# A change to a kernel

A Trainium2 kernel in Tile for eight cores. Each change is traced through the code before it is run; then its result is given, and at the end why.

## The inputs

From the reference program:

~~~python
kernel_name = 'mk_xattn_ffn_d1_seqx_r4_8b3185'
~~~

The reference program's inputs, by name, type and shape, before any split over the cores:

~~~text
x: bfloat16 [4, 512, 512]
ctx_512: bfloat16 [4, 512, 128]
L0_xattn_q_norm_w: bfloat16 [512]
L0_xattn_k_norm_w: bfloat16 [128]
L0_xattn_w_out: bfloat16 [512, 512]
L0_ffn_w_router: bfloat16 [512, 128]
L0_ffn_w_gate: bfloat16 [512, 2048]
L0_ffn_w_up: bfloat16 [512, 2048]
L0_ffn_w_down: bfloat16 [256, 512]
L0_ffn_amplitudes: bfloat16 [128, 8, 2]
L0_ffn_expert_scale: bfloat16 [128]
L0_ffn_shared_w_gate: bfloat16 [512, 512]
L0_ffn_shared_w_up: bfloat16 [512, 512]
L0_ffn_shared_w_down: bfloat16 [512, 512]
~~~

## The kernel

This version passes the check below.

~~~python
from contextlib import ExitStack
import ml_dtypes
import numpy as np
import concourse.bass as bass
from concourse import mybir
from concourse.libnrt import PhysicalAddress, logical_to_physical_core_id
from concourse.replica_groups import get_dma_mask_from_physical
BF = mybir.dt.bfloat16
F32 = mybir.dt.float32
ALU = mybir.AluOpType
ACT = mybir.ActivationFunctionType
P = 128
GROUP = [list(range(8))]
E = mybir.EngineType
BOUND2 = 75.0**2
ARRIVAL = (0, 2, 1, 3)
def input_shard_spec():
    return {
        "x": (("core_a", "core_b"), None, None),
        "ctx_512": (("core_a", "core_b"), None, None),
    }
def _tables():
    inv = 1.0 / 10000.0 ** (np.arange(0, 32, 2, dtype=np.float32) / 32.0)
    f = np.outer(np.arange(512, dtype=np.float32), inv)
    cos = np.concatenate([np.cos(f), np.cos(f)], -1)
    sin = np.concatenate([-np.sin(f), np.sin(f)], -1)
    q = np.zeros((2, P, 321), np.float32)
    i = np.arange(64)
    for h in range(2):
        for j in range(2):
            t = 2 * (128 * j + np.arange(P)) + h
            q[h, :, j * 64 : j * 64 + 32] = cos[t]
            q[h, :, j * 64 + 32 : j * 64 + 64] = sin[t]
        q[h, :, 256] = 2 * np.arange(P) + h
        q[h, :, 257:321] = 2 * i[None, :] + h >= np.arange(P)[:, None]
        q[h, :, 128:192] = np.where(2 * i[None, :] + h >= np.arange(P)[:, None], 0.0, -1e30)
    k = np.zeros((P, 256 + 128), np.float32)
    for kt in range(4):
        t = 128 * kt + np.arange(P)
        k[:, kt * 64 : kt * 64 + 32] = cos[t]
        k[:, kt * 64 + 32 : kt * 64 + 64] = sin[t]
    k[:, 256:] = np.eye(P)
    return q.astype(ml_dtypes.bfloat16), k.astype(ml_dtypes.bfloat16)
def kernel(tc, ins, outs):
    nc = tc.nc
    V, S, G, T, SP = nc.vector, nc.scalar, nc.gpsimd, nc.tensor, nc.sync
    out = outs[0]
    qt_np, kt_np = _tables()
    qtab = nc.inline_tensor(qt_np, name="qtab")
    ktab = nc.inline_tensor(kt_np, name="ktab")
    itab = nc.inline_tensor(np.tile(np.arange(256, dtype=np.float32), (P, 1)).astype(ml_dtypes.bfloat16), name="itab")
    pid = SP.partition_id()
    par = pid & 1
    with (
        tc.tile_pool(name="const", bufs=1) as cst,
        tc.tile_pool(name="w", bufs=1) as wp,
        tc.tile_pool(name="work", bufs=2) as wk,
        tc.tile_pool(name="ps", bufs=2, space=bass.MemoryType.PSUM) as pp,
    ):
        ctx = cst.tile([P, 4, P], BF, name="ctx")
        S.dma_start(out=ctx[:], in_=ins["ctx_512"][0].rearrange("(k p) c -> p k c", p=P))
        wkn = cst.tile([P, P], BF, name="wkn")
        S.dma_start(out=wkn[:], in_=ins["L0_xattn_k_norm_w"][:].unsqueeze(0).to_broadcast([P, P]))
        kc = cst.tile([P, 384], BF, name="kc")
        S.dma_start(out=kc[:], in_=ktab[:, :])
        wq = cst.tile([P, 512], BF, name="wq")
        S.dma_start(out=wq[:], in_=ins["L0_xattn_q_norm_w"][:].unsqueeze(0).to_broadcast([P, 512]))
        x = cst.tile([P, 2, 512], BF, name="x")
        xv = ins["x"][0].rearrange("(j p two) c -> two p j c", two=2, p=P)
        for j in range(2):
            SP.dma_start(out=x[:, j], in_=xv[bass.ds(par, 1)].squeeze(0)[:, j])
        qc = cst.tile([P, 321], BF, name="qc")
        SP.dma_start(out=qc[:], in_=qtab[bass.ds(par, 1)].squeeze(0))
        wr = wp.tile([P, 4, P], BF, name="wr")
        SP.dma_start(out=wr[:], in_=ins["L0_ffn_w_router"].rearrange("(a p) c -> p a c", p=P))
        wo = wp.tile([P, 4, 512], BF, name="wo")
        SP.dma_start(out=wo[:], in_=ins["L0_xattn_w_out"].rearrange("(a p) c -> p a c", p=P))
        amp = cst.tile([P, 16], BF, name="amp")
        G.dma_start(out=amp[:], in_=ins["L0_ffn_amplitudes"].rearrange("e k t -> e (k t)"))
        esc = cst.tile([P, 1], BF, name="esc")
        G.dma_start(out=esc[:], in_=ins["L0_ffn_expert_scale"][:].unsqueeze(1))
        def wload(name, lo, hi, tname):
            t = wp.tile([P, 4, hi - lo], BF, name=tname)
            SP.dma_start(out=t[:], in_=ins[name].rearrange("(a p) c -> p a c", p=P)[:, :, lo:hi])
            return t
        sg = wload("L0_ffn_shared_w_gate", 0, 512, "sg")
        su = wload("L0_ffn_shared_w_up", 0, 512, "su")
        wg, wu = [], []
        for f in range(4):
            wg.append(wload("L0_ffn_w_gate", f * 512, f * 512 + 512, f"wg{f}"))
            wu.append(wload("L0_ffn_w_up", f * 512, f * 512 + 512, f"wu{f}"))
        sd = wp.tile([P, 4, 512], BF, name="sd")
        SP.dma_start(out=sd[:], in_=ins["L0_ffn_shared_w_down"].rearrange("(a p) c -> p a c", p=P))
        wd = wp.tile([P, 2, 512], BF, name="wd")
        SP.dma_start(out=wd[:], in_=ins["L0_ffn_w_down"].rearrange("(a p) c -> p a c", p=P))
        iot = cst.tile([P, 256], BF, name="iot")
        SP.dma_start(out=iot[:], in_=itab[:, :])
        ident = kc[:, 256:384]
        nhalf = cst.tile([P, 4], F32, name="nhalf")
        V.memset(nhalf[:], -0.5)
        va = cst.tile([P, 4, 4, 33], BF, name="va")
        V.memset(va[:, :, :, 32:33], 1.0)
        warm = cst.tile([P, 512], BF, name="warm")
        V.memset(warm[:], 0.0)
        ph = [cst.tile([P, 2, 4, P], BF, name=f"ph{i}") for i in range(2)]
        phv = [t[:].rearrange("p a n q -> p (a n) q") for t in ph]
        for t in phv:
            V.memset(t[:, :, 0:64], 0.0)
        kss = cst.tile([P, 4], F32, name="kss")
        junk = wk.tile([P, 512], BF, name="junk")
        rk = cst.tile([P, 4], F32, name="rk")
        kw = wk.tile([P, 4, 4, 32], BF, name="kw")
        kr = cst.tile([P, 4, P], BF, name="kr")
        kT = cst.tile([P, 512], BF, name="kT")
        kcos = kc[:, 0:256].rearrange("p (k s d) -> p k s d", k=4, s=2)
        kn2 = cst.tile([P, 4], F32, name="kn2")
        junk2 = wk.tile([P, 512], BF, name="junk2")
        def rope(src, dst, cos, sin, tag, eng=V):
            a, b = src.shape[1], src.shape[2]
            t1 = wk.tile([P, a, b, 32], BF, name=f"r1{tag}")
            t2 = wk.tile([P, a, b, 32], BF, name=f"r2{tag}")
            V.tensor_tensor(t1[:], src[:], cos.unsqueeze(2).to_broadcast([P, a, b, 32]), ALU.mult)
            yield
            eng.tensor_tensor(t2[:, :, :, 0:16], src[:, :, :, 16:32], sin[:, :, 0:16].unsqueeze(2).to_broadcast([P, a, b, 16]), ALU.mult)
            eng.tensor_tensor(t2[:, :, :, 16:32], src[:, :, :, 0:16], sin[:, :, 16:32].unsqueeze(2).to_broadcast([P, a, b, 16]), ALU.mult)
            yield
            if a == 1:
                t1v, t2v = (t[:].rearrange("p a (g n) d -> p (a g) n d", g=4) for t in (t1, t2))
            else:
                t1v, t2v = t1[:], t2[:]
            eng.tensor_tensor(dst, t1v, t2v, ALU.add)
        def key_rope():
            V.tensor_tensor(kw[:].rearrange("p a b c -> p a (b c)"), ctx[:], wkn[:].unsqueeze(1).to_broadcast([P, 4, P]), ALU.mult)
            for kt in range(4):
                S.activation(junk[:, kt * P : kt * P + P], ctx[:, kt, :], ACT.Square, scale=P**-0.5, accum_out=kss[:, kt : kt + 1])
            ropes = rope(kw, kr[:].rearrange("p a (b c) -> p a b c", b=4), kcos[:, :, 0, :], kcos[:, :, 1, :], "k", G)
            next(ropes)
            next(ropes)
            for kt in range(4):
                S.activation(junk2[:, 0:P], kw[:, kt].rearrange("p b c -> p (b c)"), ACT.Square, accum_out=kn2[:, kt : kt + 1])
            yield
            for _ in ropes:
                pass
            kps = pp.tile([P, 512], BF, name="kps", tag="f", bufs=4)
            for kt in range(4):
                T.transpose(kps[:, kt * P : kt * P + P], kr[:, kt, :], ident)
            S.copy(kT[:], kps[:])
            yield
        def key_scale():
            V.tensor_scalar(kss[:], kss[:], 1e-5, 32.0, ALU.add, ALU.mult)
            G.tensor_tensor(rk[:], kss[:], nhalf[:], ALU.pow)
        rqs = cst.tile([P, 2], F32, name="rqs")
        qn2 = cst.tile([P, 2], F32, name="qn2")
        qsq = cst.tile([P, 2, 512], BF, name="qsq")
        junk3 = wk.tile([P, 512], BF, name="junk3")
        qws = []
        qT = [cst.tile([P, 4, P], BF, name=f"qT{j}") for j in range(2)]
        def query(j):
            st = wk.tile([P, 6], F32, name="st")
            mv = wk.tile([P, 2], F32, name="mv")
            V.bn_stats(st[:], x[:, j, :])
            V.bn_aggr(mv[:], st[:])
            rq = rqs[:, j : j + 1]
            vv = wk.tile([P, 1], F32, name="vv")
            V.tensor_scalar(vv[:], mv[:, 1:2], 1.0 + 1e-5, 1e-10, ALU.mult, ALU.add)
            G.tensor_tensor(rq, vv[:], nhalf[:, 0:1], ALU.pow)
            yield
            qw = wk.tile([P, 1, 16, 32], BF, name="qw")
            qws.append(qw)
            V.scalar_tensor_tensor(qw[:].rearrange("p a b c -> p (a b c)"), x[:, j, :], mv[:, 0:1], wq[:], ALU.subtract, ALU.mult)
            yield
            qr = wk.tile([P, 4, 4, 32], BF, name="qr")
            qtb = qc[:, j * 64 : j * 64 + 64].rearrange("p (a s d) -> p a s d", a=1, s=2)
            ropes = rope(qw, qr[:].rearrange("p n g d -> p g n d"), qtb[:, :, 0, :], qtb[:, :, 1, :], "q")
            next(ropes)
            next(ropes)
            dg = wk.tile([P, P], BF, name="dg")
            V.tensor_scalar(dg[:], ident, rq, None, ALU.mult)
            for _ in ropes:
                pass
            yield
            qps = pp.tile([P, 512], F32, name="qps", tag="f", bufs=4)
            for n in range(4):
                T.matmul(qps[:, n * P : n * P + P], lhsT=qr[:, n].rearrange("p g d -> p (g d)"), rhs=dg[:], start=True, stop=True)
            yield
            (S.copy if j == 0 else V.tensor_copy)(qT[j][:].rearrange("p a b -> p (a b)"), qps[:])
            yield
        def query_square(j):
            qw = qws[j][:].rearrange("p a b c -> p (a b c)")
            G.tensor_tensor(qsq[:, j, :], qw, qw, ALU.mult)
        def query_norm(j):
            V.tensor_scalar(junk3[:], qsq[:, j, :], rqs[:, j : j + 1], 0.0, ALU.mult, ALU.add, accum_out=qn2[:, j : j + 1])
        mask = qc[:, 128:256]
        def fill(n):
            wps = pp.tile([P, 512], F32, name="wps", tag="f", bufs=4)
            for _ in range(n):
                T.matmul(wps[:], lhsT=warm[:, 0:P], rhs=warm[:], start=True, stop=True)
        def causal():
            sp = sps.tile([P, 2, 512], F32, name="sp", tag="s")
            for gi in range(2):
                T.matmul(sp[:, gi, :], lhsT=ident, rhs=mask.unsqueeze(1).to_broadcast([P, 4, P]), start=True, stop=False)
            return sp
        def products(j, kt, gp, sp=None):
            first = sp is None
            if first:
                sp = sps.tile([P, 2, 512], F32, name="sp", tag="s")
            for gi in range(2):
                r = slice(64 * gp + 32 * gi, 64 * gp + 32 * gi + 32)
                T.matmul(sp[:, gi, :], lhsT=kT[r, kt * P : kt * P + P], rhs=qT[j][r, :, :], start=first, stop=True)
            return sp
        def half_products(j, gp, preset):
            kt = 2 * j + 1
            sp = sps.tile([P, 2, 512], F32, name="sp", tag="s")
            if preset:
                for gi in range(2):
                    T.matmul(sp[:, gi, 0:256], lhsT=ident, rhs=mask[:, 0:64].unsqueeze(1).to_broadcast([P, 4, 64]), start=True, stop=False)
            for gi in range(2):
                r = slice(64 * gp + 32 * gi, 64 * gp + 32 * gi + 32)
                T.matmul(sp[:, gi, 0:256], lhsT=kT[r, kt * P : kt * P + P], rhs=qT[j][r, :, 64:P], start=not preset, stop=True)
            return sp
        def exps(kt, sp):
            pt = wk.tile([P, 2, 4, P], BF, name="pt", bufs=6)
            S.activation(pt[:].rearrange("p a n q -> p (a n q)"), sp[:].rearrange("p a c -> p (a c)"), ACT.Exp, scale=rk[:, kt : kt + 1])
            return pt
        def half_exps(j, gp, sp):
            S.activation(
                ph[gp][:, :, :, 64:P],
                sp[:, :, 0:256].rearrange("p a (n q) -> p a n q", n=4),
                ACT.Exp,
                scale=rk[:, 2 * j + 1 : 2 * j + 2],
            )
        def hide(pv):
            V.tensor_tensor(pv, pv, qc[:, 257:321].unsqueeze(1).to_broadcast([P, pv.shape[1], 64]), ALU.mult)
        def av_tiles():
            return [pp.tile([P, 8, 33], F32, name="av", tag="f", bufs=4) for _ in range(2)]
        def values(j, kt, gp, pt, av):
            half = kt == 2 * j + 1
            for gi in range(2):
                for n in range(4):
                    T.matmul(
                        av[gp][:, gi * 4 + n, :],
                        lhsT=ph[gp][:, gi, n, :] if half else pt[:, gi, n, :],
                        rhs=va[:, kt, 2 * gp + gi, :],
                        start=(kt == 0 and gi == 0 and n == 0),
                        stop=(half and gi == 1 and n == 3),
                        skip_group_check=True,
                    )
        def normalised(gp, av, ao, at):
            rec = wk.tile([P, 8], F32, name="rec")
            V.reciprocal(rec[:], av[gp][:, :, 32])
            V.tensor_tensor(
                ao[:, at : at + 256].rearrange("p (h d) -> p h d", h=8),
                av[gp][:, :, 0:32],
                rec[:].unsqueeze(2).to_broadcast([P, 8, 32]),
                ALU.mult,
            )
        def transposed(src, nblk, name, eng=None, at=0, between=None):
            tp = pp.tile([P, 512], BF, name="tp", tag="f", bufs=4)
            for b in range(nblk):
                if between and 2 * b == nblk:
                    between()
                T.transpose(tp[:, b * P : b * P + P], src[:, at + b * P : at + b * P + P], ident)
            dst = wk.tile([P, nblk, P], BF, name=name)
            (eng or S.copy)(dst[:].rearrange("p a b -> p (a b)"), tp[:, 0 : nblk * P])
            return dst
        def w_out_transposed(dst, cts=range(4), eng=None):
            for c in cts[::2]:
                wps = pp.tile([P, 2, 512], BF, name="wps", tag="f", bufs=4)
                for i in range(2):
                    for a in range(4):
                        T.transpose(wps[:, i, a * P : a * P + P], wo[:, a, (c + i) * P : (c + i) * P + P], ident)
                yield
                (eng or V).tensor_copy(dst[:, c : c + 2, :], wps[:])
        woT = wp.tile([P, 4, 512], BF, name="woT")
        def careful_attention():
            krs = wk.tile([P, 4, P], BF, name="krs", bufs=1)
            V.tensor_tensor(krs[:], kr[:], rk[:].unsqueeze(2).to_broadcast([P, 4, P]), ALU.mult)
            ksT = wk.tile([P, 512], BF, name="ksT", bufs=1)
            kp = pp.tile([P, 512], BF, name="kp", tag="f", bufs=4)
            for kt in range(4):
                T.transpose(kp[:, kt * P : kt * P + P], krs[:, kt, :], ident)
            S.copy(ksT[:], kp[:])
            tq = wk.tile([P, 1], F32, name="tq", bufs=1)
            V.tensor_copy(tq[:], qc[:, 256:257])
            pen = wk.tile([P, 256], F32, name="pen", bufs=1)
            V.tensor_scalar(pen[:], iot[:], tq[:], -1e30, ALU.is_gt, ALU.mult)
            aos = cst.tile([P, 2, 512], BF, name="aos")
            woS = wk.tile([P, 4, 512], BF, name="woS", bufs=1)
            for _ in w_out_transposed(woS):
                pass
            bank = pp.tile([P, 512], F32, name="bank", tag="f", bufs=4)
            tp, op = bank[:].bitcast(BF), bank[:, 256:288]
            with tc.For_i(0, 4, 1, hint_engines=()) as n:
                for j in range(2):
                    L = 256 * j + 256
                    qn = wk.tile([P, P], BF, name="qn")
                    V.tensor_copy(qn[:], qT[j][:, bass.ds(n, 1), :].rearrange("p a q -> p (a q)"))
                    for g in range(4):
                        r = slice(32 * g, 32 * g + 32)
                        T.matmul(bank[:, 0:L], lhsT=qn[r, :], rhs=ksT[r, 0:L], start=True, stop=True)
                        V.tensor_tensor(bank[:, L - 256 : L], bank[:, L - 256 : L], pen[:], ALU.add)
                        nm = wk.tile([P, 1], F32, name="snm")
                        V.tensor_reduce(nm[:], bank[:, 0:L], mybir.AxisListType.X, ALU.max, negate=True)
                        pr = wk.tile([P, 512], BF, name="spr")
                        dn = wk.tile([P, 1], F32, name="sdn")
                        S.activation(pr[:, 0:L], bank[:, 0:L], ACT.Exp, bias=nm[:], accum_out=dn[:])
                        V.reciprocal(dn[:], dn[:])
                        pT = wk.tile([P, 4, P], BF, name="spT")
                        for kt in range(L // P):
                            T.transpose(tp[:, kt * P : kt * P + P], pr[:, kt * P : kt * P + P], ident)
                        S.copy(pT[:, 0 : L // P, :].rearrange("p a b -> p (a b)"), tp[:, 0:L])
                        for kt in range(L // P):
                            T.matmul(op, lhsT=pT[:, kt, :], rhs=ctx[:, kt, g * 32 : g * 32 + 32], start=(kt == 0), stop=(kt == L // P - 1))
                        V.tensor_scalar(aos[:, j, bass.ds(n * 32 + g * 128, 32)], op, dn[:], None, ALU.mult)
            for j in range(2):
                aT = transposed(aos[:, j], 4, "aT")
                yp = pp.tile([P, 512], F32, name="syp", tag="f", bufs=4)
                for ct in range(4):
                    T.matmul(yp[:], lhsT=aT[:, ct, :], rhs=woS[:, ct, :], start=(ct == 0), stop=(ct == 3))
                V.tensor_tensor(x[:, j, :], yp[:], x[:, j, :], ALU.add)
                V.memset(qT[j][:], 0.0)
            V.tensor_copy(yp0[:], x[:, 0, :])
            stats(yp0, st0)
            V.memset(va[:, :, :, 0:32], 0.0)
            for t in av1:
                V.memset(t[:], 0.0)
            for t in pts:
                V.memset(t[:], 1.0)
            for t in sp1:
                V.memset(t[:], 0.0)
        def residual(j):
            yp = pp.tile([P, 512], F32, name="yp", tag="f", bufs=4)
            T.matmul(yp[:], lhsT=ident, rhs=x[:, j, :], start=True, stop=False)
            return yp
        def outproj(yp, aT, cts=range(4)):
            for i, ct in enumerate(cts):
                T.matmul(yp[:], lhsT=aT[:, i, :], rhs=woT[:, ct, :], start=False, stop=(ct == 3))
        def stat_tiles():
            return [wk.tile([P, n], F32, name=f"ln{n}{i}") for i, n in enumerate((6, 2, 1, 1))]
        def stats(yp, tiles):
            st, mv, vv, rs = tiles
            V.bn_stats(st[:], yp[:])
            V.bn_aggr(mv[:], st[:])
            V.tensor_scalar(vv[:], mv[:, 1:2], 1e-5, None, ALU.add)
            G.tensor_tensor(rs[:], vv[:], nhalf[:, 0:1], ALU.pow)
        def normed(yp, tiles, parts=1):
            _, mv, _, rs = tiles
            xn = wk.tile([P, 512], BF, name="xn2")
            for i in range(parts):
                c = slice(i * 512 // parts, (i + 1) * 512 // parts)
                V.tensor_scalar(xn[:, c], yp[:, c], mv[:, 0:1], rs[:], ALU.subtract, ALU.mult)
            return xn
        def mm4(ps, xT, w, c=slice(0, 512)):
            for ct in range(4):
                T.matmul(ps, lhsT=xT[:, ct, :], rhs=w[:, ct, c], start=(ct == 0), stop=(ct == 3))
        def router_logits(xT, exp=True):
            lp = pp.tile([P, P], F32, name="lp", tag="f", bufs=4)
            mm4(lp[:], xT, wr, slice(0, P))
            t8 = wk.tile([P, 8], F32, name="t8")
            V.max(t8[:], lp[:])
            nm = wk.tile([P, 1], F32, name="nm")
            V.tensor_scalar(nm[:], t8[:, 0:1], -1.0, None, ALU.mult)
            ee = wk.tile([P, P], F32, name="ee")
            zz = wk.tile([P, 1], F32, name="zz")
            if exp:
                S.activation(ee[:], lp[:], ACT.Exp, bias=nm[:], accum_out=zz[:])
            else:
                V.tensor_scalar(nm[:], nm[:], 0.5, None, ALU.mult)
                th = wk.tile([P, P], F32, name="th")
                S.activation(th[:], lp[:], ACT.Tanh, bias=nm[:], scale=0.5)
                dn = wk.tile([P, P], F32, name="dn")
                V.tensor_scalar(dn[:], th[:], -1.0, 1.0, ALU.mult, ALU.add)
                V.reciprocal(dn[:], dn[:])
                V.scalar_tensor_tensor(ee[:], th[:], 1.0, dn[:], ALU.add, ALU.mult, accum_out=zz[:])
            return lp, t8, ee, zz
        def router_top(lp, t8, ee, zz):
            em = wk.tile([P, P], BF, name="em")
            s4 = wk.tile([P, 1], F32, name="s4")
            V.scalar_tensor_tensor(em[:], lp[:], t8[:, 3:4], ee[:], ALU.is_ge, ALU.mult, accum_out=s4[:])
            V.scalar_tensor_tensor(zz[:], zz[:], 1e-8, s4[:], ALU.mult, ALU.add)
            V.reciprocal(zz[:], zz[:])
            return em, zz
        def router_mix(em, zz):
            emT = transposed(em, 1, "emT")
            yield
            cp = pp.tile([P, 8], F32, name="cp", tag="f", bufs=4)
            T.matmul(cp[:], lhsT=emT[:, 0, :], rhs=mix[:], start=True, stop=True)
            cc = wk.tile([P, 8], F32, name="cc")
            V.tensor_scalar(cc[:], cp[:], zz[:], None, ALU.mult)
            yield cc
        def pieces(t, n):
            return [((o // P) % 2, t[:, o : o + P]) for o in range(0, n, P)]
        class Ffn:
            def __init__(self, yp, xT, split=False):
                self.yp, self.xT, self.acc, self.split = yp, xT, None, split
                self.sl = {}
                self.mxT = [wk.tile([P, P], BF, name=f"mxT{b}") for b in range(2)]
            def gate(self, f):
                g = gps.tile([P, 512], F32, name="g", tag="g")
                mm4(g[:], self.xT, wg[f])
                self.sl[f] = wk.tile([P, 512], BF, name="sl", bufs=3)
                S.activation(self.sl[f][:], g[:], ACT.Silu)
            def features(self, w):
                ps = gps.tile([P, 4, P], F32, name="ft", tag="g")
                for b in range(4):
                    for ct in range(4):
                        T.matmul(ps[:, b, :], lhsT=w[:, ct, b * P : b * P + P], rhs=self.xT[:, ct, :], start=(ct == 0), stop=(ct == 3))
                return ps
            def shared_gate(self):
                g = self.features(sg)
                self.ss = wk.tile([P, 4, P], BF, name="ss")
                S.activation(self.ss[:], g[:], ACT.Silu)
            def shared_up(self):
                u = self.features(su)
                self.shT = wk.tile([P, 4, P], BF, name="shT")
                V.tensor_tensor(self.shT[:], u[:], self.ss[:], ALU.mult)
            def up(self, f):
                u = gps.tile([P, 512], F32, name="u", tag="g")
                mm4(u[:], self.xT, wu[f])
                self.u = f, u
            def basis(self):
                f, u = self.u
                pr = wk.tile([P, 512], BF, name="pr", bufs=3)
                for kk in range(2):
                    c = slice(kk * 256, kk * 256 + 256)
                    self.weigh(pr[:, c], u[:, c], f, kk, c)
                if f == 0:
                    self.acc = pr
                else:
                    na = wk.tile([P, 512], BF, name="acc")
                    V.tensor_tensor(na[:], self.acc[:], pr[:], ALU.add)
                    self.acc = na
            def weigh(self, dst, u, f, kk, c):
                V.scalar_tensor_tensor(dst, u, self.cc[:, 2 * f + kk : 2 * f + kk + 1], self.sl[f][:, c], ALU.mult, ALU.mult)
            def folded(self):
                h = wk.tile([P, 256], BF, name="fold")
                V.tensor_tensor(h[:], self.acc[:, 0:256], self.acc[:, 256:512], ALU.add)
                return h
            def last(self):
                us = [gps.tile([P, 512], F32, name="u", tag="g") for _ in range(2)]
                prs = []
                for kk in range(2):
                    c = slice(kk * 256, kk * 256 + 256)
                    mm4(us[kk][:, c], self.xT, wu[3], c)
                h = self.folded()
                pr = wk.tile([P, 256], BF, name="pl0")
                self.weigh(pr[:], us[0][:, 0:256], 3, 0, slice(0, 256))
                self.mix_in(pieces(h, 256), first=True)
                self.mix_in(pieces(pr, 256))
                for b in range(2):
                    pb = wk.tile([P, P], BF, name=f"pl1{b}")
                    c = slice(256 + b * P, 256 + b * P + P)
                    self.weigh(pb[:], us[1][:, c], 3, 1, c)
                    self.mix_in([(b, pb[:])], last=True)
                    self.mix_out(b, S.copy if b == 0 else V.tensor_copy)
            def shared_down(self):
                for b in range(4):
                    T.matmul(self.yp[:], lhsT=self.shT[:, b, :], rhs=sd[:, b, :], start=False, stop=False, skip_group_check=True)
            def mix_in(self, srcs, first=False, last=False):
                if first:
                    if self.split:
                        self.mp = [pp.tile([P, P], F32, name="mp", tag="f", bufs=4)[:] for _ in range(2)]
                    else:
                        mp = pp.tile([P, 2, P], F32, name="mp", tag="f", bufs=4)
                        self.mp = [mp[:, b, :] for b in range(2)]
                n = len(srcs)
                for i, (b, src) in enumerate(srcs):
                    T.matmul(self.mp[b], lhsT=src, rhs=ident, start=first and (self.split or i == 0), stop=last and i >= n - 2, skip_group_check=True)
            def mix_out(self, b, copy):
                copy(self.mxT[b][:], self.mp[b])
            def down(self):
                for b in range(2):
                    T.matmul(self.yp[:], lhsT=self.mxT[b][:], rhs=wd[:, b, :], start=False, stop=(b == 1), skip_group_check=True)
            def result(self):
                y = [wk.tile([P, 256], BF, name=f"y{i}") for i in range(2)]
                V.tensor_copy(y[0][:], self.yp[:, 0:256])
                S.copy(y[1][:], self.yp[:, 256:512])
                return y
            def residue(self):
                self.yr = wk.tile([P, 512], F32, name="yr")
                S.copy(self.yr[:], self.yp[:])
            def last_down(self):
                y = []
                for i in range(2):
                    c = slice(i * 256, i * 256 + 256)
                    ps = gps.tile([P, 512], F32, name="ld", tag="g")
                    for b in range(2):
                        T.matmul(ps[:, 0:256], lhsT=self.mxT[b][:], rhs=wd[:, b, c], start=(b == 0), stop=(b == 1))
                    y.append(wk.tile([P, 256], BF, name=f"yl{i}"))
                    V.tensor_tensor(y[i][:], ps[:, 0:256], self.yr[:, c], ALU.add)
                return y
        ov = out.rearrange("b (j p t) c -> j p b t c", j=2, t=2)
        every = [[cst.tile([P, 2, 512], BF, name=f"every{j}{b}") for b in range(4)] for j in range(2)]
        def route(src, dst):
            ps, pd = (logical_to_physical_core_id(c, 0) for c in (src, dst))
            pa = PhysicalAddress.from_phys(pd)
            return pa.pnc, pa.rid, get_dma_mask_from_physical(ps, pd)
        def gather(ys):
            slots = [t for e in every for t in e]
            with tc.collective(replica_groups=GROUP, shared_outs=[t[:] for t in slots], sems=5) as cc:
                groups = [(cc.sems[0], ARRIVAL, 0)] + [(cc.sems[1 + b], (b,), 1) for b in ARRIVAL]
                for j, y in enumerate(ys):
                    for arm in tc.SwitchCoreId([E.Pool], n=128):
                        me, base = arm.logical, arm.logical - arm.logical % 8
                        if me == base:
                            if j == 0:
                                cc.wait_entry_barrier(synchronizes=[t[:] for t in slots])
                            for sem, bs, jj in groups:
                                if jj == j:
                                    total = sum(2 * route(base + r, base)[2].bit_count() for b in bs for r in (2 * b, 2 * b + 1) if r)
                                    cc.wait_inc(sem, total, acquire=[every[j][b][:] for b in bs])
                        else:
                            tid, rid, mask = route(me, base)
                            b, h = divmod(me - base, 2)
                            for i in range(2):
                                cc.remote_dma(
                                    every[j][b][:, h, i * 256 : i * 256 + 256],
                                    y[i][:],
                                    remote_sem=cc.sems[0 if j == 0 else 1 + b],
                                    pid=tid,
                                    routing_id=rid,
                                    dma_engine_mask=mask,
                                )
                    with tc.If(pid == 0):
                        for i in range(2):
                            SP.dma_start(out=ov[j, :, 0, 0, i * 256 : i * 256 + 256], in_=y[i][:])
                        SP.dma_start(out=ov[j, :, 0, 1], in_=every[j][0][:, 1])
                        for b in ARRIVAL[1:]:
                            SP.dma_start(out=ov[j, :, b], in_=every[j][b][:])
        pools = ExitStack()
        sps = pools.enter_context(tc.tile_pool(name="sps", bufs=2, space=bass.MemoryType.PSUM))
        with tc.manual_schedule(engines={E.PE, E.Activation, E.DVE, E.Pool}):
            fill(11)
            ks, q0, q1 = key_rope(), query(0), query(1)
            next(ks)
            next(q0)
            next(q0)
            sp = [causal() for gp in range(2)]
            fill(1)
            next(ks)
            key_scale()
            G.tensor_copy(va[:, :, :, 0:32], ctx[:].rearrange("p k (g d) -> p k g d", g=4))
            a2 = cst.tile([P, 16], F32, name="a2")
            G.tensor_tensor(a2[:], amp[:], amp[:], ALU.mult)
            next(q0)
            next(q0)
            w0, w2 = w_out_transposed(woT, (0, 1)), w_out_transposed(woT, (2, 3))
            next(w0)
            next(q0)
            next(q1)
            next(q1)
            next(q1)
            p00 = [exps(0, products(0, 0, gp, sp[gp])) for gp in range(2)]
            next(w2)
            half_exps(0, 0, half_products(0, 0, True))
            query_square(0)
            query_square(1)
            next(q1)
            for _ in w0:
                pass
            next(q1)
            half_exps(0, 1, half_products(0, 1, False))
            for _ in w2:
                pass
            yp0 = residual(0)
            q10 = exps(0, products(1, 0, 0))
            av0 = av_tiles()
            values(0, 0, 0, p00[0], av0)
            values(0, 1, 0, None, av0)
            q11 = exps(0, products(1, 0, 1))
            hide(phv[1][:, :, 64:P])
            query_norm(0)
            ao = [cst.tile([P, 256], BF, name=f"ao0{gp}") for gp in range(2)]
            ao1 = cst.tile([P, 512], BF, name="ao1")
            rk2 = cst.tile([P, 4], F32, name="rk2")
            V.tensor_tensor(rk2[:], rk[:], rk[:], ALU.mult)
            mx2 = cst.tile([P, 2], BF, name="mx2")
            V.tensor_tensor(rk2[:], rk2[:], kn2[:], ALU.mult)
            normalised(0, av0, ao[0], 0)
            query_norm(1)
            V.tensor_tensor(qn2[:], qn2[:], rqs[:], ALU.mult)
            values(0, 0, 1, p00[1], av0)
            values(0, 1, 1, None, av0)
            V.tensor_reduce(mx2[:, 0:1], qn2[:], mybir.AxisListType.X, ALU.max)
            V.tensor_reduce(mx2[:, 1:2], rk2[:], mybir.AxisListType.X, ALU.max)
            q20 = exps(1, products(1, 1, 0))
            normalised(1, av0, ao[1], 0)
            bps = pp.tile([1, 2, P], F32, name="bps", tag="f", bufs=4)
            for i in range(2):
                T.matmul(bps[:, i, :], lhsT=mx2[:, i : i + 1], rhs=ident, start=True, stop=True)
            aTa = transposed(ao[0], 2, "aTa", V.tensor_copy)
            s21 = products(1, 1, 1)
            aTb = transposed(ao[1], 2, "aTb", V.tensor_copy)
            q21 = exps(1, s21)
            outproj(yp0, aTa, (0, 1))
            s30 = products(1, 2, 0)
            outproj(yp0, aTb, (2, 3))
            bmx = cst.tile([1, 2], F32, name="bmx")
            V.tensor_reduce(bmx[:], bps[:], mybir.AxisListType.X, ALU.max)
            safe = cst.tile([1, 1], mybir.dt.int32, name="safe")
            V.tensor_scalar(safe[:], bmx[:, 0:1], bmx[:, 1:2], BOUND2, ALU.mult, ALU.is_le)
            q30 = exps(2, s30)
            pk = cst.tile([P, 8], F32, name="pk")
            a2v = a2[:].rearrange("p (k t) -> p k t", t=2)
            V.tensor_tensor(pk[:], a2v[:, :, 0], a2v[:, :, 1], ALU.add)
            psum_ = cst.tile([P, 1], F32, name="psum_")
            V.tensor_reduce(psum_[:], pk[:], mybir.AxisListType.X, ALU.add)
            V.tensor_scalar(psum_[:], psum_[:], 1e-8, None, ALU.add)
            st0 = stat_tiles()
            stats(yp0, st0)
            hide(q30[:].rearrange("p a n q -> p (a n) q")[:, :, 0:64])
            av1 = av_tiles()
            values(1, 0, 0, q10, av1)
            values(1, 0, 1, q11, av1)
            fill(1)
            ok = nc.values_load(safe[0:1, 0:1], min_val=0, max_val=1)
            s31 = products(1, 2, 1)
            pts = [q20, q21, q30]
            sp1 = [s31]
            with tc.If(ok == 0, preferred_fallthrough_block=False):
                careful_attention()
            q31 = exps(2, s31)
            xn0 = normed(yp0, st0, 2)
            half_exps(1, 0, half_products(1, 0, False))
            values(1, 1, 0, q20, av1)
            values(1, 1, 1, q21, av1)
            values(1, 2, 0, q30, av1)
            fill(1)
            half = []
            xT0 = transposed(xn0, 4, "xT", V.tensor_copy, between=lambda: half.append(half_products(1, 1, False)))
            half_exps(1, 1, half[0])
            r0 = router_logits(xT0)
            hide(q31[:].rearrange("p a n q -> p (a n) q")[:, :, 0:64])
            for gp in range(2):
                hide(phv[gp][:, :, 64:P])
            V.reciprocal(psum_[:], psum_[:])
            escf = cst.tile([P, 1], F32, name="escf")
            V.tensor_copy(escf[:], esc[:])
            mix = cst.tile([P, 8], BF, name="mix")
            V.tensor_scalar(mix[:], pk[:], psum_[:], escf[:], ALU.mult, ALU.mult)
            pools.close()
            gps = pools.enter_context(tc.tile_pool(name="gps", bufs=4, space=bass.MemoryType.PSUM))
            f0 = Ffn(yp0, xT0)
            f0.shared_gate()
            values(1, 2, 1, q31, av1)
            for gp in range(2):
                values(1, 3, gp, None, av1)
                normalised(gp, av1, ao1, 256 * gp)
            e0 = router_top(*r0)
            f0.shared_up()
            yp1 = residual(1)
            f0.gate(0)
            m0 = router_mix(*e0)
            next(m0)
            aT1 = transposed(ao1, 4, "aT")
            f0.gate(1)
            f0.cc = next(m0)
            f0.up(0)
            f0.basis()
            outproj(yp1, aT1)
            st1 = stat_tiles()
            stats(yp1, st1)
            f0.up(1)
            f0.basis()
            f0.gate(2)
            xn1 = normed(yp1, st1)
            f0.up(2)
            f0.basis()
            f0.shared_down()
            xT1 = transposed(xn1, 4, "xT")
            f0.gate(3)
            r1 = router_logits(xT1, exp=False)
            f0.up(3)
            f0.basis()
            h0 = f0.folded()
            e1 = router_top(*r1)
            f1 = Ffn(yp1, xT1, split=True)
            f1.shared_gate()
            f1.shared_up()
            f1.gate(0)
            f1.up(0)
            f0.mix_in(pieces(h0, 256), first=True, last=True)
            for b in range(2):
                f0.mix_out(b, S.copy)
            m1 = router_mix(*e1)
            next(m1)
            f0.down()
            f1.cc = next(m1)
            f1.basis()
            y0 = f0.result()
            f1.gate(1)
            f1.up(1)
            f1.basis()
            f1.shared_down()
            f1.residue()
            f1.gate(2)
            f1.up(2)
            f1.basis()
            f1.gate(3)
            f1.last()
            y1 = f1.last_down()
        gather([y0, y1])
        pools.close()
~~~

## The check

Each version is built for the chip and then run in the instruction-level simulator with its race detector on. The run must end, and the outputs must be finite and agree with the reference within bounds. A version can fail by a data race, a semaphore race, a deadlock, NaN or inf, wrong values, a read of memory that it has not written, or a refusal by the build. The simulator fills memory that was never written with NaN and refuses most reads of bytes that still belong to an earlier tile. Tile gives a tile its slot at its first write; tiles of one tag take their slots in the order in which the code first writes them, while other ready work may be reordered; a deadlock over slots is found when the kernel is built. The race detector takes semaphore waits and drains, with what follows from them, as order. Queue order serves between TensorE's matmuls and transposes, except in the row-tile case below; on another engine it does not order a compute instruction's write after an earlier compute instruction's read, whatever the distance. It also counts as data races, when nothing orders them, two engines on one PSUM bank and 32-partition quadrant, reads included; two matmuls from different row tiles of one tiling mode into one bank and quadrant; and two Pool instructions in which different Q7 cores both read or both write the same 16 partitions, the cores being counted from each operand's start partition. A wait on an engine's compute instruction covers its earlier compute instructions. Most reads of SBUF or PSUM bytes last written under another tensor's name are refused, padding included.

## Change 1, to the kernel above

~~~diff
--- before.py
+++ after.py
@@ -320,14 +320,11 @@
                 V.tensor_tensor(x[:, j, :], yp[:], x[:, j, :], ALU.add)
                 V.memset(qT[j][:], 0.0)
             V.tensor_copy(yp0[:], x[:, 0, :])
-            stats(yp0, st0)
             V.memset(va[:, :, :, 0:32], 0.0)
-            for t in av1:
+            for t in ao + [s110]:
                 V.memset(t[:], 0.0)
-            for t in pts:
+            for t in (q10, q11):
                 V.memset(t[:], 1.0)
-            for t in sp1:
-                V.memset(t[:], 0.0)
         def residual(j):
             yp = pp.tile([P, 512], F32, name="yp", tag="f", bufs=4)
             T.matmul(yp[:], lhsT=ident, rhs=x[:, j, :], start=True, stop=False)
@@ -548,77 +545,69 @@
             next(w0)
             next(q0)
             next(q1)
+            query_square(0)
             next(q1)
             next(q1)
+            query_square(1)
             p00 = [exps(0, products(0, 0, gp, sp[gp])) for gp in range(2)]
             next(w2)
             half_exps(0, 0, half_products(0, 0, True))
-            query_square(0)
-            query_square(1)
             next(q1)
             for _ in w0:
                 pass
+            query_norm(0)
             next(q1)
             half_exps(0, 1, half_products(0, 1, False))
-            for _ in w2:
-                pass
-            yp0 = residual(0)
             q10 = exps(0, products(1, 0, 0))
+            rk2 = cst.tile([P, 4], F32, name="rk2")
+            mx2 = cst.tile([P, 2], BF, name="mx2")
+            V.tensor_tensor(rk2[:], rk[:], rk[:], ALU.mult)
+            query_norm(1)
+            V.tensor_tensor(rk2[:], rk2[:], kn2[:], ALU.mult)
+            V.tensor_tensor(qn2[:], qn2[:], rqs[:], ALU.mult)
+            V.tensor_reduce(mx2[:, 1:2], rk2[:], mybir.AxisListType.X, ALU.max)
+            V.tensor_reduce(mx2[:, 0:1], qn2[:], mybir.AxisListType.X, ALU.max)
+            hide(phv[1][:, :, 64:P])
             av0 = av_tiles()
             values(0, 0, 0, p00[0], av0)
             values(0, 1, 0, None, av0)
-            q11 = exps(0, products(1, 0, 1))
-            hide(phv[1][:, :, 64:P])
-            query_norm(0)
-            ao = [cst.tile([P, 256], BF, name=f"ao0{gp}") for gp in range(2)]
-            ao1 = cst.tile([P, 512], BF, name="ao1")
-            rk2 = cst.tile([P, 4], F32, name="rk2")
-            V.tensor_tensor(rk2[:], rk[:], rk[:], ALU.mult)
-            mx2 = cst.tile([P, 2], BF, name="mx2")
-            V.tensor_tensor(rk2[:], rk2[:], kn2[:], ALU.mult)
-            normalised(0, av0, ao[0], 0)
-            query_norm(1)
-            V.tensor_tensor(qn2[:], qn2[:], rqs[:], ALU.mult)
-            values(0, 0, 1, p00[1], av0)
-            values(0, 1, 1, None, av0)
-            V.tensor_reduce(mx2[:, 0:1], qn2[:], mybir.AxisListType.X, ALU.max)
-            V.tensor_reduce(mx2[:, 1:2], rk2[:], mybir.AxisListType.X, ALU.max)
-            q20 = exps(1, products(1, 1, 0))
-            normalised(1, av0, ao[1], 0)
             bps = pp.tile([1, 2, P], F32, name="bps", tag="f", bufs=4)
             for i in range(2):
                 T.matmul(bps[:, i, :], lhsT=mx2[:, i : i + 1], rhs=ident, start=True, stop=True)
+            q11 = exps(0, products(1, 0, 1))
+            ao = [cst.tile([P, 256], BF, name=f"ao0{gp}") for gp in range(2)]
+            ao1 = cst.tile([P, 512], BF, name="ao1")
+            bmx = cst.tile([1, 2], F32, name="bmx")
+            V.tensor_reduce(bmx[:], bps[:], mybir.AxisListType.X, ALU.max)
+            normalised(0, av0, ao[0], 0)
+            safe = cst.tile([1, 1], mybir.dt.int32, name="safe")
+            V.tensor_scalar(safe[:], bmx[:, 0:1], bmx[:, 1:2], BOUND2, ALU.mult, ALU.is_le)
+            values(0, 0, 1, p00[1], av0)
+            values(0, 1, 1, None, av0)
+            s110 = products(1, 1, 0)
+            normalised(1, av0, ao[1], 0)
+            yp0 = residual(0)
+            fill(1)
+            ok = nc.values_load(safe[0:1, 0:1], min_val=0, max_val=1)
+            with tc.If(ok == 0, preferred_fallthrough_block=False):
+                careful_attention()
+            q20 = exps(1, s110)
             aTa = transposed(ao[0], 2, "aTa", V.tensor_copy)
+            for _ in w2:
+                pass
             s21 = products(1, 1, 1)
             aTb = transposed(ao[1], 2, "aTb", V.tensor_copy)
             q21 = exps(1, s21)
             outproj(yp0, aTa, (0, 1))
-            s30 = products(1, 2, 0)
             outproj(yp0, aTb, (2, 3))
-            bmx = cst.tile([1, 2], F32, name="bmx")
-            V.tensor_reduce(bmx[:], bps[:], mybir.AxisListType.X, ALU.max)
-            safe = cst.tile([1, 1], mybir.dt.int32, name="safe")
-            V.tensor_scalar(safe[:], bmx[:, 0:1], bmx[:, 1:2], BOUND2, ALU.mult, ALU.is_le)
-            q30 = exps(2, s30)
-            pk = cst.tile([P, 8], F32, name="pk")
-            a2v = a2[:].rearrange("p (k t) -> p k t", t=2)
-            V.tensor_tensor(pk[:], a2v[:, :, 0], a2v[:, :, 1], ALU.add)
-            psum_ = cst.tile([P, 1], F32, name="psum_")
-            V.tensor_reduce(psum_[:], pk[:], mybir.AxisListType.X, ALU.add)
-            V.tensor_scalar(psum_[:], psum_[:], 1e-8, None, ALU.add)
+            q30 = exps(2, products(1, 2, 0))
             st0 = stat_tiles()
             stats(yp0, st0)
-            hide(q30[:].rearrange("p a n q -> p (a n) q")[:, :, 0:64])
             av1 = av_tiles()
             values(1, 0, 0, q10, av1)
             values(1, 0, 1, q11, av1)
-            fill(1)
-            ok = nc.values_load(safe[0:1, 0:1], min_val=0, max_val=1)
+            hide(q30[:].rearrange("p a n q -> p (a n) q")[:, :, 0:64])
             s31 = products(1, 2, 1)
-            pts = [q20, q21, q30]
-            sp1 = [s31]
-            with tc.If(ok == 0, preferred_fallthrough_block=False):
-                careful_attention()
             q31 = exps(2, s31)
             xn0 = normed(yp0, st0, 2)
             half_exps(1, 0, half_products(1, 0, False))
@@ -633,6 +622,12 @@
             hide(q31[:].rearrange("p a n q -> p (a n) q")[:, :, 0:64])
             for gp in range(2):
                 hide(phv[gp][:, :, 64:P])
+            pk = cst.tile([P, 8], F32, name="pk")
+            a2v = a2[:].rearrange("p (k t) -> p k t", t=2)
+            V.tensor_tensor(pk[:], a2v[:, :, 0], a2v[:, :, 1], ALU.add)
+            psum_ = cst.tile([P, 1], F32, name="psum_")
+            V.tensor_reduce(psum_[:], pk[:], mybir.AxisListType.X, ALU.add)
+            V.tensor_scalar(psum_[:], psum_[:], 1e-8, None, ALU.add)
             V.reciprocal(psum_[:], psum_[:])
             escf = cst.tile([P, 1], F32, name="escf")
             V.tensor_copy(escf[:], esc[:])
~~~

### Trace

1. The hunks, in order.
 - `careful_attention` tail: drops `stats(yp0, st0)`. It now zeroes `ao + [s110]` instead of `av1`, sets `q10, q11` to one instead of `pts`, and drops `sp1`.
 - Schedule, front: `query_square(0)` and `query_square(1)` move among the `next(q1)` calls, and `query_norm(0)` moves up (Pool, then Vector; `qsq`, `qn2`, `junk3`).
 - Schedule, middle: the drain of `w2` moves below the `If`, `residual(0)` moves just above it, and the `rk2`, `mx2`, `bps`, `bmx`, `safe` chain moves up (tag `f`, 4 slots).
 - The `If` moves ahead of `exps(1, s110)`, so `s110` stays live across it (tag `s`, 2 slots).
 - One `fill(1)` moves; `pk` and `psum_` move to just before the reciprocal.

2. Does `query_square(1)` find its tile? `qws.append(qw)` runs in the second `next` of a generator. For `q1` the calls are: first (rq), `query_square(0)`, second (qw appended), third (rope), `query_square(1)`. `qws[1]` exists. For `q0`, `qws[0]` was appended by the two early calls. The fourth `next(q1)` issues the qps matmuls and the fifth copies into `qT[1]`; `products(1, 0, 0)` comes after the fifth. The counts agree.

3. Are the inputs of the safety bound complete when used? `qn2[:, 0:1]` is written by `query_norm(0)` and column 1 by `query_norm(1)`; the multiply by `rqs` follows both. `rqs` columns come from the Pool `pow` of each query's first step. `rk2` is rk squared and then times `kn2`; `rk` comes from `key_scale`, and `kn2` from the activations in `key_rope`, both earlier. `mx2` columns 1 and 0 are written before the `bps` matmuls. `bmx` is read from `bps` after both. Same tile names and same operand shapes; nothing unwritten is read.

4. Slots of tag `f`, by first write. Before `next(w2)` the w0 tile is live. The first write of w2's tile (call it D) makes two live; q1's qps makes three. Draining w0 and copying qT[1] leave only D. Then `av0[0]` is first written by `values(0, 0, 0, ...)`, `bps` next, and `av0[1]` only at `values(0, 0, 1, ...)`: D, av0[0], bps, av0[1], exactly four. `residual(0)` needs a fifth. Who frees one? The `bmx` reduction and `normalised(0, ...)` precede it on Vector and depend only on Tensor work already issued, so two slots come free. `fill(1)` takes the other, or the one that `normalised(1, ...)` frees. No Tensor instruction waits on a Vector instruction that waits for a later Tensor one.

5. Can the `If` body live with D and `yp0` held? Two slots remain. Inside: `kp`, then the first `wps` of `woS`; the second `wps` waits for the copy of `kp`, which precedes it. `bank` waits for a `wps` copy, also earlier. In the loop only `bank` is live. Afterwards `tp` and `syp` for j = 0, and again for j = 1, each freed by its copy or add. Two suffice. Does a slot held for long block later ones in turn? `yp0` in the old order is held while more than four `f` tiles pass, so the slots come from what is free.

6. After the `If`: aTa's `tp` takes a free slot, the w2 drain releases D, then aTb's `tp`, then `av1[0]` and `av1[1]`. The peak is four. `outproj(yp0, aTb, (2, 3))` reads `woT[:, 2:4]`, which the drain writes before it in program order. `outproj(yp0, aTa, (0, 1))` reads the half written by w0.

7. Tag `s`: the order up to `s31` is two causal tiles, half(0,0), half(0,1), 1-0-0, 1-0-1, `s110`, `s21`, 1-2-0, `s31`. Each is read by one ScalarE exp before its slot comes back. `s110` across the `If` takes one slot, and the body takes no `s` tile. Reuse puts different row tiles into one bank (gp 0 at rows 0 and 32, gp 1 at 64 and 96), but an exp that waited for the former matmuls lies between. Tag `pt` at six holds q10, q11, q20, q21, q30, q31 once p00 is spent.

8. Do `hide` and the half tiles still line up? `hide(phv[1]...)` follows `half_exps(0, 1, ...)` and precedes `values(0, 1, 1, ...)`. `ph[0]` was masked in PSUM by the preset. `half_exps(1, ...)` rewrites both only after those values, and Tile tracks that as a write after read.

9. Does the fallback still give the right result? At the new point `x` gets the attention output and `qT` becomes 0. `yp0` gets the new `x[:, 0]`. The later `outproj(yp0, ...)` adds transposes of `ao`, now zero. Does the accumulate see the Vector-written data? The Trainium skill's PSUM page says Vector writes leave has_written alone and a matmul without first_mm adds where the bit is set. `residual(0)` set it over the whole bank, so the data is kept and zero is added. Statistics are now taken after the `If` on both paths, so the dropped `stats` is not missed.

10. Second half of the fallback: `s110` zero gives q20 = 1; later products use zero `qT[1]`, hence 1; q10 and q11 are set to 1. `va` values are 0 and its ones column stays, so the denominators are positive and `ao1` is 0. `yp1` is the identity times the updated `x[:, 1]`. All closure names (`ao`, `s110`, `q10`, `q11`, `yp0`) are bound before the call. The PSUM memset of `s110` is F32, legal for Vector.

11. Could the Vector write inside the accumulation group that `residual(0)` leaves open be refused? It is new: formerly the group had stopped at ct 3. The printed lines show no such check on a Vector write; the Trainium skill says such writes do not affect the bits. This remains a small doubt only.

12. `pk` and `psum_` move whole, with `a2` written on Pool long before, and the reciprocal still follows. Buffers do not grow.

13. Weighing: no fault is met. The riskiest new access is D and `yp0` held across the `If` with four `f` slots; it is closed by `kp`, `wps` and `bank` each being freed by the copy before the next needs a place. The Vector overwrite of `yp0` before `outproj` is closed by the bits that `residual(0)` sets. The forecast is a pass.

Verdict before the run: it passes the check (chance of passing: 83 in 100).

### Result

The version deadlocked.

~~~text
concourse.bass_interp.DeadlockException: Deadlock detected!
Tile kp_421 (needed by I-417, BassTileConditionalBlock from kernel.py::592) is waiting for a slot of tag 'f' of pool 'ps' (bufs=4); only 2 of that tag's slots are held (by wps_300, yp_399), but this control-flow block can't start until as many are free as its body uses.
If the tiles on a line above must be live at the same time, raise bufs= for their tag or give some of them another tag.
Core 0, ins I-637, InstActivation from kernel.py::223 deadlocked waiting for instruction I-633, InstMemset from kernel.py::325 to complete in instruction I-637
Core 0, ins I-637, InstActivation from kernel.py::223 deadlocked waiting for instruction I-417, BassTileConditionalBlock from kernel.py::592 to start in instruction I-637
Core 0, ins I-639, InstMatmult from kernel.py::262 deadlocked waiting for instruction I-631, InstMemset from kernel.py::325 to complete in instruction I-639
Core 0, ins I-639, InstMatmult from kernel.py::262 deadlocked waiting for instruction I-417, BassTileConditionalBlock from kernel.py::592 to start in instruction I-639
Core 0, ins I-639, InstMatmult from kernel.py::262 deadlocked waiting for instruction I-623, InstMatmult from kernel.py::319 to start in instruction I-639
Core 0, ins I-640, InstMatmult from kernel.py::262 deadlocked waiting for instruction I-631, InstMemset from kernel.py::325 to complete in instruction I-640
Core 0, ins I-640, InstMatmult from kernel.py::262 deadlocked waiting for instruction I-639, InstMatmult from kernel.py::262 to start in instruction I-640
Core 0, ins I-640, InstMatmult from kernel.py::262 deadlocked waiting for instruction I-623, InstMatmult from kernel.py::319 to start in instruction I-640
Core 0, ins I-642, InstTensorCopy from kernel.py::264 deadlocked waiting for instruction I-639, InstMatmult from kernel.py::262 to complete in instruction I-642
[cut]
~~~

## Trying a fix

The message says that the `If` block, I-417, cannot start: `kp_421`, its body's first tile, waits for tag `f`, bufs=4, with `wps_300` and `yp_399` held. Recounted, `wps_300` is the second tile D of `woT`: `next(w2)` writes it, and the change moved its copy, `for _ in w2`, below the `If`. `yp_399` is `residual(0)`. Two free slots do not satisfy the block, so the body's reservation is likely three: four minus `yp0`, which it touches. Before the change `yp0` and both `av1` were held, all touched by the body, and one slot sufficed. D is untouched there, and its copy waits behind the block that waits for its slot. The repair tried here is to free D before the `If`; draining just before `residual(0)` keeps the early bound chain ahead on Vector. No other printed `f` tile straddles it.

~~~diff
--- before.py
+++ after.py
@@ -587,4 +587,6 @@
             s110 = products(1, 1, 0)
             normalised(1, av0, ao[1], 0)
+            for _ in w2:
+                pass
             yp0 = residual(0)
             fill(1)
@@ -594,6 +596,4 @@
             q20 = exps(1, s110)
             aTa = transposed(ao[0], 2, "aTa", V.tensor_copy)
-            for _ in w2:
-                pass
             s21 = products(1, 1, 1)
             aTb = transposed(ao[1], 2, "aTb", V.tensor_copy)
~~~

D is copied and released before `residual(0)`, so only `yp0` holds an `f` slot at the `If` and three are free. The copy needs only transposes issued long before, and `woT` is complete before either `outproj`. No tile is added. The remaining risk is a fault hidden by the deadlock, chiefly the Vector write into the still open group of `yp0`, or a reservation above three; both look unlikely. Chance of passing: 85 in 100.

The patched version passed the check.

The run confirms that copying D before the `If` admits the block with `yp0` held; it was not run on a chip. It prints no reservation, so "three" remains an inference, and it does not show whether the fallback ran. `kp_421` is the body's first tile of tag `f`; `krs` and `ksT`, in another pool, come before it in the body. The patch cures the fault for the check. It gives up only the deferral of D's copy past the block. Making the body reuse one `f` tile might be another place to mend.

## Why change 1 failed

The rule comes from the message: a conditional block is admitted as a unit, when as many slots are free as its body uses; here that number was likely the tag's four less those already held by tiles that the body touches. Before the change, the copy for w2 stood ahead of the block, and the three `f` tiles held there were all written by the body as well. Likely the body was therefore fitted to the one slot they left.

On a chip. The build stops while the instructions are being ordered, so no program exists and nothing reaches a chip.

The trace in hindsight. Step 5 failed: "Two suffice." It ran the body tile by tile, each copy freeing a slot before the next write, and took that as enough for the block to start. Step 6 let the w2 drain release D after the `If` and missed that the block could not start while D was held. Step 13 then named the right place, D and `yp0` held across the `If`, and closed it with the argument of step 5.

Step 11 closed on the absence of a printed check. The patched version keeps the write to `yp0` after `residual(0)`, so the build does accept it; whether any run took the fallback is not shown.

To carry over. When a change moves a Tile conditional or leaves a pool tile pending across it, count the slots of that tile's tag that the body uses as one demand at entry and compare them with those free or already held by tiles that the body touches, watching especially for held tiles that the body does not touch and whose last reader comes after the block.
